# A change to a kernel

A Trainium2 kernel in Tile for eight cores. Each change is traced through the code before it is run; then its result is given, and at the end why.

## The inputs

From the reference program:

~~~python
kernel_name = 'mk_flamingo_gated_d1_seqx_r2_437b8b'
~~~

The reference program's inputs, by name, type and shape, before any split over the cores:

~~~text
x: bfloat16 [8, 1024, 512]
ctx_768: bfloat16 [8, 1024, 384]
g_xattn: bfloat16 [1]
g_ffn: bfloat16 [1]
L0_xattn_Wq: bfloat16 [512, 512]
L0_xattn_Wk: bfloat16 [384, 512]
L0_xattn_Wv: bfloat16 [384, 512]
L0_xattn_Wo: bfloat16 [512, 512]
L0_xattn_bo: bfloat16 [512]
L0_ffn_Wq: bfloat16 [512, 512]
L0_ffn_bq: bfloat16 [512]
L0_ffn_Wk: bfloat16 [512, 512]
L0_ffn_bk: bfloat16 [512]
L0_ffn_Wv: bfloat16 [512, 512]
L0_ffn_bv: bfloat16 [512]
L0_ffn_Wp: bfloat16 [512, 512]
L0_ffn_bp: bfloat16 [512]
L0_ffn_Wr: bfloat16 [15, 512]
L0_ffn_br: bfloat16 [15]
L0_ffn_Ws: bfloat16 [2, 512]
L0_ffn_bs: bfloat16 [2]
L0_ffn_temperature: bfloat16 [16, 1, 1]
L0_ffn_query_embedding: bfloat16 [16, 1, 32]
~~~

## The kernel

This version passes the check below. Parts that the changes do not touch are left out, as marked.

~~~python
from concourse import bass, mybir
from concourse.masks import make_identity
BF = mybir.dt.bfloat16
F32 = mybir.dt.float32
I32 = mybir.dt.int32
AF = mybir.ActivationFunctionType
ALU = mybir.AluOpType
AX = mybir.AxisListType
GROUPS = [list(range(8))]
LN_EPS = 1e-5
F_SHIFT = -28.0
R_LO = 1e-30
# ... lines 13 to 16 left out
def exact_path(tc, ins, out):
    nc = tc.nc
    V, S, T, G, SP = nc.vector, nc.scalar, nc.tensor, nc.gpsimd, nc.sync
    gd = nc.dram_tensor("gath_exact", [8, 128, 4096], BF)
    def bcast(ap, p=128):
        return ap.unsqueeze(0).to_broadcast([p] + list(ap.shape))
    with tc.sbuf_pool(name="ec", bufs=1) as ec, tc.sbuf_pool(name="ew", bufs=2) as ew, \
            tc.psum_pool(name="es", bufs=2) as es, tc.psum_pool(name="et", bufs=1) as et, \
            tc.psum_pool(name="em", bufs=2) as em:
        def load(nm, shape, src, tag=None):
# ... lines 27 to 33 left out
        x_sb = load("e_x", [128, 8, 512], ins["x"][0].rearrange("(t p) d -> p t d", p=128))
        c_sb = load("e_c", [128, 8, 384], ins["ctx_768"][0].rearrange("(t p) d -> p t d", p=128))
        ident = ec.tile([128, 128], BF, name="e_id")
        make_identity(nc, ident[:])
        nhalf = ec.tile([128, 16], F32, name="e_nh")
        V.memset(nhalf[:], -0.5)
        g2 = ec.tile([128, 2], BF, name="e_g2")
        SP.dma_start(out=g2[:, 0:1], in_=bcast(ins["g_xattn"][:]))
        SP.dma_start(out=g2[:, 1:2], in_=bcast(ins["g_ffn"][:]))
# ... lines 43 to 54 left out
        def tpose(dst, srcs, p=128):
# ... lines 56 to 62 left out
        def norm_T(dst, src):
            for t in range(8):
                st = ew.tile([128, 6], F32, name="e_st")
                mv = ew.tile([128, 2], F32, name="e_mv")
                V.bn_stats(st[:], src[:, t, :])
                V.bn_aggr(mv[:], st[:])
                rs = ew.tile([128, 1], F32, name="e_rs")
                G.tensor_scalar(rs[:], mv[:, 1:2], 1.0, LN_EPS, op0=ALU.mult, op1=ALU.add)
                G.tensor_tensor(rs[:], rs[:], nhalf[:, 0:1], op=ALU.pow)
                xn = ew.tile([128, 512], BF, name="e_xn")
# ... lines 73 to 88 left out
        def attend(dst, qT, kT, v, nh, hd, scale):
            for t in range(8):
                for h in range(nh):
                    r0, ct = (h * hd) % 128, (h * hd) // 128
# ... lines 93 to 106 left out
                    for k in range(8):
                        T.matmul(o[:, 0:hd], pT[:, k, :], v[:, k, h * hd:(h + 1) * hd], start=k == 0, stop=k == 7)
                    V.tensor_scalar(dst[:, t, h * hd:(h + 1) * hd], o[:, 0:hd], sm[:], None, op0=ALU.mult)
        cT = ec.tile([128, 3, 1024], BF, name="e_cT")
        xT = ec.tile([128, 4, 1024], BF, name="e_xT")
        qT = ec.tile([128, 4, 1024], BF, name="e_qT")
        kT = ec.tile([128, 4, 1024], BF, name="e_kT")
        v = ec.tile([128, 8, 512], BF, name="e_v")
        o = ec.tile([128, 8, 512], BF, name="e_o")
        x2 = ec.tile([128, 8, 512], F32, name="e_x2")
        rows_T(cT, c_sb, 3)
        norm_T(xT, x_sb)
        cols(qT, load_w("L0_xattn_Wq", 4), 4, xT)
        cols(kT, load_w("L0_xattn_Wk", 3), 3, cT)
        rows(cT, load_w("L0_xattn_Wv", 3), 3, lambda t, p: V.tensor_copy(v[:, t, :], p[:]))
        attend(o, qT, kT, v, 8, 64, 64 ** -0.5)
        rows_T(xT, o, 4)
        bo = load_b("L0_xattn_bo", ins["L0_xattn_bo"][:], 512)
        def add_x(t, p):
            V.tensor_tensor(x2[:, t, :], p[:], bo[:], op=ALU.add)
            V.scalar_tensor_tensor(x2[:, t, :], x2[:, t, :], tg[:, 0:1], x_sb[:, t, :], op0=ALU.mult, op1=ALU.add)
        rows(xT, load_w("L0_xattn_Wo", 4), 4, add_x)
        norm_T(xT, x2)
        def load_wT(nm):
            w = load_w(nm, 4)
            wT = ec.tile([128, 4, 512], BF, name="e_wT", tag="wT")
            for it in range(4):
                tpose(wT[:, it, :].rearrange("p (a o) -> p a o", a=4), [w[:, a, it * 128:(it + 1) * 128] for a in range(4)])
            return wT
        bias = {n: load_b(f"L0_ffn_{n}", ins[f"L0_ffn_{n}"][:], 512) for n in ("bq", "bk", "bv", "bp")}
        qe = load_b("L0_ffn_query_embedding", ins["L0_ffn_query_embedding"][:, 0, :].flatten(), 512)
        def heads(ap):
            return ap.rearrange("p (h d) -> p h d", d=32)
        def q_row(t, p):
            q = ew.tile([128, 512], F32, name="e_q")
            V.tensor_tensor(q[:], p[:], bias["bq"][:], op=ALU.add)
            sq = ew.tile([128, 512], F32, name="e_sq")
            V.tensor_tensor(sq[:], q[:], q[:], op=ALU.mult)
            n = ew.tile([128, 16], F32, name="e_n")
            V.tensor_reduce(n[:], heads(sq[:]), axis=AX.X, op=ALU.add)
            G.tensor_tensor(n[:], n[:], nhalf[:], op=ALU.pow)
            V.tensor_tensor(heads(q[:]), heads(q[:]), n[:].unsqueeze(2).to_broadcast([128, 16, 32]), op=ALU.mult)
            V.tensor_tensor(o[:, t, :], q[:], qe[:], op=ALU.add)
        rows(xT, load_wT("L0_ffn_Wq"), 4, q_row)
        rows_T(qT, o, 4)
        def k_row(t, p):
            q = ew.tile([128, 512], F32, name="e_q")
            V.tensor_tensor(q[:], p[:], bias["bk"][:], op=ALU.add)
            V.tensor_tensor(heads(o[:, t, :]), heads(q[:]), sp[:].unsqueeze(2).to_broadcast([128, 16, 32]), op=ALU.mult)
        rows(xT, load_wT("L0_ffn_Wk"), 4, k_row)
        rows_T(kT, o, 4)
        rows(xT, load_wT("L0_ffn_Wv"), 4, lambda t, p: V.tensor_tensor(v[:, t, :], p[:], bias["bv"][:], op=ALU.add))
        attend(o, qT, kT, v, 16, 32, 1.0)
        rows_T(xT, o, 4)
        wrs = ec.tile([17, 512], BF, name="e_wrs")
        SP.dma_start(out=wrs[0:15, :], in_=ins["L0_ffn_Wr"][:, :])
        SP.dma_start(out=wrs[15:17, :], in_=ins["L0_ffn_Ws"][:, :])
        brs = ec.tile([128, 17], BF, name="e_brs")
        SP.dma_start(out=brs[:, 0:15], in_=bcast(ins["L0_ffn_br"][:]))
        SP.dma_start(out=brs[:, 15:17], in_=bcast(ins["L0_ffn_bs"][:]))
# ... lines 167 to 169 left out
        def gate(t, p):
# ... lines 171 to 177 left out
            V.tensor_scalar(e[:, 0:15], l[:, 0:15], m8[:, 0:1], None, op0=ALU.subtract)
            V.tensor_scalar(e[:, 15:18], m8[:, 0:3], m8[:, 0:1], None, op0=ALU.subtract)
            V.tensor_scalar(e[:, 18:20], l[:, 15:17], m2[:], None, op0=ALU.subtract)
            S.activation(e[:], e[:], AF.Exp)
# ... lines 182 to 185 left out
            V.reciprocal(sm[:, 0:2], sm[:, 0:2])
# ... lines 187 to 194 left out
        for t in range(8):
            p = em.tile([128, 512], F32, name="e_pj")
            for i in range(4):
                T.matmul(p[:, 0:17], xT[:, i, t * 128:(t + 1) * 128], wrsT[:, i, :], start=i == 0, stop=i == 3)
            gate(t, p)
        def fin(t, p):
            q = ew.tile([128, 512], F32, name="e_q")
            V.scalar_tensor_tensor(q[:], p[:], g[:, t:t + 1], bias["bp"][:], op0=ALU.mult, op1=ALU.add)
            V.scalar_tensor_tensor(o[:, t, :], q[:], tg[:, 1:2], x2[:, t, :], op0=ALU.mult, op1=ALU.add)
        rows(xT, load_wT("L0_ffn_Wp"), 4, fin)
        with tc.collective(replica_groups=GROUPS, shared_outs=[gd[:, :, :]], sems=1) as cc:
            (recv,) = cc.sems
            inc = cc.remote_dma_broadcast_einops(gd[:, :, :], o[:].rearrange("p t c -> p (t c)"),
                                                 remote_sem=recv, repeat="R p f -> S R p f")
            cc.wait_inc(recv, inc, acquire=[gd[:, :, :]])
        for r in range(8):
            SP.dma_start(out=out[r, :, :].rearrange("(t p) d -> p t d", p=128),
                         in_=gd[r, :, :].rearrange("p (t d) -> p t d", d=512))
# ... lines 213 to 229 stand in the diff
    c_d = ins["ctx_768"][0]
    from contextlib import ExitStack
    with ExitStack() as es:
        cst = es.enter_context(tc.sbuf_pool(name="cst", bufs=1))
# ... lines 234 to 241 stand in the diff
            turn[kind] += 1
# ... lines 243 to 259 stand in the diff
        wT = [cst.tile([128, 4, 512], BF, name=f"wT{i}") for i in range(4)]
        wrsT = cst.tile([128, 4, 17], BF, name="wrsT")
        wrs = cst.tile([17, 512], BF, name="wrs")
        ident = cst.tile([128, 128], BF, name="ident")
        ones = cst.tile([128, 128], BF, name="ones")
        bo_b = cst.tile([128, 512], BF, name="bo_b")
        bq_b = cst.tile([128, 512], BF, name="bq_b")
        bv_b = cst.tile([128, 512], BF, name="bv_b")
        bp_b = cst.tile([128, 512], BF, name="bp_b")
        qe_b = cst.tile([128, 512], BF, name="qe_b")
# ... lines 270 to 278 stand in the diff
        tg = cst.tile([128, 2], F32, name="tg")
        nhalf = cst.tile([128, 4], F32, name="nhalf")
        rr = cst.tile([128, 192], F32, name="rr")
        rx = rr[:, 0:64].rearrange("p (c a q h) -> p c a q h", c=4, a=4, q=2)
        rf = rr[:, 64:192].rearrange("p (c a q h) -> p c a q h", c=4, a=4, q=2)
        def bcast(ap, p=128):
# ... lines 285 to 315 stand in the diff
        SP.dma_start(out=wrs[0:15, :], in_=ins["L0_ffn_Wr"][:, :])
# ... lines 317 to 322 stand in the diff
        G.memset(vx[:, :, :, 64:65], 1.0)
        G.memset(vf[:, :, :, 32:33], 1.0)
        def transpose4(dst, srcs, eng=None):
            n = len(srcs)
            p = bank("mm", [128, 4, 128], BF)
            for i, s in enumerate(srcs):
                T.transpose(p[:, i, :], s, ident[:])
            if eng is S:
                S.copy(dst, p[:, 0:n, :])
# ... lines 332 to 376 stand in the diff
        def wrs_transpose():
            p = bank("mm", [128, 4, 18], BF)
            for i in range(4):
                T.transpose(p[:, i, 0:17], wrs[:, i * 128:(i + 1) * 128], ident[0:17, 0:17])
            V.tensor_copy(wrsT[:], p[:, :, 0:17])
# ... lines 382 to 387 stand in the diff
                for j in range(2):
                    kt = 2 * kp + k
                    T.matmul(s[:, j, k, :], kT[64 * j:64 * j + 64, pr, kt * 128:(kt + 1) * 128],
                             qT[64 * j:64 * j + 64, pr, c * 256:(c + 1) * 256],
                             start=True, stop=True, skip_group_check=True)
            p = pp.tile([128, 2, 2, 256], BF, name="p")
            S.activation(p[:], s[:], AF.Exp, scale=64 ** -0.5)
            P[("x", c, pr, kp)] = p
# ... lines 396 to 402 stand in the diff
            for k in range(2):
                for j in range(2):
                    for q in range(2):
                        T.matmul(a[:, q, j, :], p[:, j, k, q * 128:(q + 1) * 128], vx[:, 2 * kp + k, 2 * pr + j, 0:65],
                                 start=kp == 0 and k == 0 and j == 0 and q == 0, stop=kp == 3 and k == 1,
                                 skip_group_check=True)
            if kp == 3:
                r = rx[:, c, pr]
# ... lines 411 to 436 stand in the diff
                    for q in range(2):
                        T.matmul(a[:, q, 2 * u + j, :], p[:, j, k, q * 128:(q + 1) * 128],
                                 vf[:, 2 * kp + k, 4 * Q + 2 * u + j, 0:33],
# ... lines 440 to 459 stand in the diff
            transpose4(oT[t][:], [o[:, t % 2, i * 128:(i + 1) * 128] for i in range(4)])
        def xp2(t):
            p = bank("mm", [128, 512], F32)
            o = oT.pop(t)
# ... lines 464 to 475 stand in the diff
                ct = 2 * cp + j
                for i in range(4):
                    T.matmul(p[:, j, :], wT[0][:, i, ct * 128:(ct + 1) * 128], late["ynT"][:, i, c * 256:(c + 1) * 256],
                             start=i == 0, stop=i == 3, skip_group_check=True)
            for j in range(2):
                ct = 2 * cp + j
                V.tensor_scalar(fkT[:, ct, c * 256:(c + 1) * 256], p[:, j, :], bk_f[:, ct:ct + 1], spk[:, ct:ct + 1],
                                op0=ALU.add, op1=ALU.mult)
        def f_v(t):
            p = bank("mm", [128, 512], F32)
            for i in range(4):
                T.matmul(p[:], late["ynT"][:, i, t * 128:(t + 1) * 128], wT[1][:, i, :], start=i == 0, stop=i == 3)
            V.tensor_tensor(vf[:, t, :, 0:32], p[:].rearrange("p (h d) -> p h d", d=32),
                            bv_b[:].rearrange("p (h d) -> p h d", d=32), op=ALU.add)
        qrow = {}
# ... lines 491 to 504 stand in the diff
            y = wk.tile([128, 32], F32, name="qy")
            u = wk.tile([128, 32], F32, name="qu")
            h = wk.tile([128, 32], F32, name="qh")
            V.tensor_scalar(u[:].bitcast(I32), a[:].bitcast(I32), 1, None, op0=ALU.logical_shift_right)
            V.tensor_scalar(y[:].bitcast(I32), u[:].bitcast(I32), -1.0, float(0x5F3759DF), op0=ALU.mult, op1=ALU.add)
            V.tensor_scalar(h[:], a[:], -0.5, None, op0=ALU.mult)
            for _ in range(3):
                V.tensor_tensor(u[:], y[:], y[:], op=ALU.mult)
# ... lines 513 to 519 stand in the diff
                G.tensor_tensor(qb[:], m[:], qe_b[:], op=ALU.add)
                qrow[(c, i)] = qb
        def f_q3(t):
            qb = qrow.pop((t // 2, t % 2))
            if t == 0:
                late["fqT"] = cst.tile([128, 4, 1024], BF, name="fqT", tag="A")
            transpose4(late["fqT"][:, :, t * 128:(t + 1) * 128], [qb[:, k * 128:(k + 1) * 128] for k in range(4)])
        hT = {}
        def fp0(c, Q):
            if Q == 0:
                hT[c] = wk.tile([128, 2, 4, 128], BF, name="hT")
            p = bank("mm", [128, 4, 128], BF)
            for i in range(2):
                T.transpose(p[:, i, :], osb[("f", c)][:, i, Q * 128:(Q + 1) * 128], ident[:])
            V.tensor_copy(hT[c][:, :, Q, :], p[:, 0:2, :])
        gt = {}
        def fp1(c):
            lg = bank("mm", [128, 2, 17], F32)
            for i in range(2):
                for k in range(4):
                    T.matmul(lg[:, i, :], hT[c][:, i, k, :], wrsT[:, k, :], start=i == 0 and k == 0, stop=k == 3,
                             skip_group_check=True)
            n = 2
            ls = wk.tile([128, n, 17], F32, name="ls")
            V.tensor_tensor(ls[:], lg[:], brs_b[:].unsqueeze(1).to_broadcast([128, n, 17]), op=ALU.add)
            e = wk.tile([128, n, 20], F32, name="e")
            m8 = wk.tile([128, n, 8], F32, name="m8")
            m2 = wk.tile([128, n], F32, name="m2")
            for i in range(n):
                V.max(m8[:, i, :], ls[:, i, 0:15])
            V.tensor_tensor(m2[:], ls[:, :, 15], ls[:, :, 16], op=ALU.max)
            V.tensor_tensor(e[:, :, 0:15], ls[:, :, 0:15], m8[:, :, 0:1].to_broadcast([128, n, 15]), op=ALU.subtract)
# ... lines 552 to 561 stand in the diff
            V.tensor_reduce(sm[:, :, 2], e[:, :, 15:18], axis=AX.X, op=ALU.add)
            rc = wk.tile([128, n, 2], F32, name="rc")
            V.reciprocal(rc[:], sm[:, :, 0:2])
            sw = wk.tile([128, n, 2], F32, name="sw")
            V.tensor_tensor(sw[:], e[:, :, 18:20], rc[:, :, 1:2].to_broadcast([128, n, 2]), op=ALU.mult)
            g = wk.tile([128, n], F32, name="g")
            gs = wk.tile([128, n], F32, name="gs")
# ... lines 569 to 572 left out
            V.tensor_tensor(g[:], g[:], gs[:], op=ALU.add)
            V.tensor_scalar(g[:], g[:], 2.0, tg[:, 1:2], op0=ALU.mult, op1=ALU.mult)
            gt[c] = g
            gt[("res", c)] = wk.tile([128, 2, 512], BF, name="res")
        def fp3(c, i):
            p = bank("mm", [128, 512], F32)
            for k in range(4):
# ... lines 580 to 600 stand in the diff
        flag = fl.tile([128, 1], I32, name="flag")
        flags = fl.tile([128, 8, 1], I32, name="flags")
        fsum = fl.tile([128, 1], I32, name="fsum")
        def in_range(lo, hi, k):
            V.tensor_scalar(okm[:, lo:hi], rr[:, lo:hi], R_LO, None, op0=ALU.is_ge)
            V.scalar_tensor_tensor(okm[:, lo:hi], rr[:, lo:hi], R_HI, okm[:, lo:hi], op0=ALU.is_le, op1=ALU.mult)
            V.tensor_reduce(cnt[:, k:k + 1], okm[:, lo:hi], axis=AX.X, op=ALU.add)
        def share_flag():
            V.tensor_tensor(cntb[:], cnt[:, 0:1], cnt[:, 1:2], op=ALU.add)
            p = bank("mm", [128, 1], F32)
            T.matmul(p[:], ones[:], cntb[:], start=True, stop=True)
            V.tensor_scalar(flag[:], p[:], float(128 * 192) - 0.5, None, op0=ALU.is_lt)
            with tc.collective(replica_groups=GROUPS, shared_outs=[flags[:]], sems=1) as cc:
                (recv,) = cc.sems
                inc = cc.remote_dma_broadcast_einops(flags[:], flag[:], remote_sem=recv, repeat="R p f -> S p R f")
# ... lines 616 to 627 stand in the diff
            V.tensor_scalar(tg[:], tg[:], -2.0, 1.0, op0=ALU.mult, op1=ALU.add)
# ... lines 629 to 753 stand in the diff
~~~

## The check

Each version is built for the chip and then run in the instruction-level simulator with its race detector on. The run must end, and the outputs must be finite and agree with the reference within bounds. A version can fail by a data race, a semaphore race, a deadlock, NaN or inf, wrong values, a read of memory that it has not written, or a refusal by the build. The simulator fills memory that was never written with NaN and refuses most reads of bytes that still belong to an earlier tile. Tile gives a tile its slot at its first write; tiles of one tag take their slots in the order in which the code first writes them, while other ready work may be reordered; a deadlock over slots is found when the kernel is built.

## Change 1, to the kernel above

~~~diff
--- before.py
+++ after.py
@@ -213,17 +213,11 @@
 def kernel(tc, ins, outs):
     nc = tc.nc
     out = outs[0]
-    V, S, T, G, SP = nc.vector, nc.scalar, nc.tensor, nc.gpsimd, nc.sync
-    x_d = ins["x"][0]
-    c_d = ins["ctx_768"][0]
-    sizes = [2, 2, 2, 1, 1]
-    gath = [nc.dram_tensor(f"gath{i}", [8, 128, 512 * n], BF) for i, n in enumerate(sizes)]
-    from contextlib import ExitStack
     with tc.sbuf_pool(name="fl", bufs=1) as fl:
-        bad = main_path(tc, ins, out, gath, fl)
+        bad = main_path(tc, ins, out, fl)
     with tc.If(bad != 0):
         exact_path(tc, ins, out)
-def main_path(tc, ins, out, gath, fl):
+def main_path(tc, ins, out, fl):
     nc = tc.nc
     V, S, T, G, SP = nc.vector, nc.scalar, nc.tensor, nc.gpsimd, nc.sync
     x_d = ins["x"][0]
@@ -234,8 +228,8 @@
         wk = es.enter_context(tc.sbuf_pool(name="wk", bufs=2))
         pp = es.enter_context(tc.sbuf_pool(name="pp", bufs=10))
         ps = es.enter_context(tc.psum_pool(name="ps", bufs=1))
-        ring = {"s": [0, 2], "av": [6, 4], "mm": [7, 5]}
-        turn = {"s": 0, "av": 0, "mm": 0}
+        ring = {"s": [0, 2], "ax": [6, 4], "af": [4], "mm": [7, 5]}
+        turn = {"s": 0, "ax": 0, "af": 0, "mm": 0}
         def bank(kind, shape, dt):
             r = ring[kind]
             b = r[turn[kind] % len(r)]
@@ -243,17 +237,17 @@
             n = "x".join(str(v) for v in shape[1:]) + ("b" if dt == BF else "")
             nm = f"{kind}{b}_{n}"
             return ps.tile(shape, dt, name=nm, tag=nm, offset=b * 2048)
-        x_sb = cst.tile([128, 8, 512], BF, name="x_sb")
+        x_sb = cst.tile([128, 8, 512], BF, name="x_sb", tag="G0")
         x2 = cst.tile([128, 8, 512], F32, name="x2")
         c_sb = cst.tile([128, 8, 384], BF, name="c_sb", tag="A")
         cT = cst.tile([128, 3, 1024], BF, name="cT", tag="Y")
-        xnT = cst.tile([128, 4, 1024], BF, name="xnT")
+        xnT = cst.tile([128, 4, 1024], BF, name="xnT", tag="G1")
         wq = cst.tile([128, 4, 512], BF, name="wq", tag="B")
         wkk = cst.tile([128, 3, 512], BF, name="wkk")
         wv = cst.tile([128, 3, 512], BF, name="wv")
         wo = cst.tile([128, 4, 512], BF, name="wo")
-        qT = cst.tile([128, 4, 1024], BF, name="qT")
-        kT = cst.tile([128, 4, 1024], BF, name="kT")
+        qT = cst.tile([128, 4, 1024], BF, name="qT", tag="G2")
+        kT = cst.tile([128, 4, 1024], BF, name="kT", tag="G3")
         vx = cst.tile([128, 8, 8, 66], BF, name="vx")
         fkT = cst.tile([128, 4, 1024], BF, name="fkT")
         vf = cst.tile([128, 8, 16, 34], BF, name="vf")
@@ -270,9 +264,9 @@
         brs_b = cst.tile([128, 17], BF, name="brs_b")
         bk_c = cst.tile([128, 4], BF, name="bk_c")
         bk_f = cst.tile([128, 4], F32, name="bk_f")
-        tm_c = cst.tile([128, 4], BF, name="tm_c")
+        tm_r = cst.tile([128, 16], BF, name="tm_r")
         spk = cst.tile([128, 4], F32, name="spk")
-        sp1 = cst.tile([128, 4], F32, name="sp1")
+        sp1 = cst.tile([128, 16], F32, name="sp1")
         bps = cst.tile([128, 512], F32, name="bps")
         bos = cst.tile([128, 512], F32, name="bos")
         g2 = cst.tile([128, 2], BF, name="g2")
@@ -285,31 +279,29 @@
             return ap.unsqueeze(0).to_broadcast([p] + list(ap.shape))
         SP.dma_start(out=x_sb[:, 0, :], in_=x_d[0:128, :])
         S.dma_start(out=x_sb[:, 1, :], in_=x_d[128:256, :])
-        with nc.allow_non_contiguous_dma(reason="tiny per-partition parameters"):
-            tv = ins["L0_ffn_temperature"][:, 0, 0].rearrange("(t g) -> g t", g=4)
-            for g in range(4):
-                G.dma_start(out=tm_c[g * 32:(g + 1) * 32, :], in_=tv[g:g + 1, :].to_broadcast([32, 4]))
-            G.dma_start(out=g2[:, 0:1], in_=bcast(ins["g_xattn"][:]))
-            G.dma_start(out=g2[:, 1:2], in_=bcast(ins["g_ffn"][:]))
-            G.dma_start(out=bk_c[:], in_=ins["L0_ffn_bk"][:].rearrange("(t p) -> p t", p=128))
-        SP.dma_start(out=c_sb[:, 0:4, :], in_=c_d[0:512, :].rearrange("(t p) c -> p t c", p=128))
+        SP.dma_start(out=tm_r[:], in_=bcast(ins["L0_ffn_temperature"][:, 0, 0]))
+        S.dma_start(out=c_sb[:, 0:2, :], in_=c_d[0:256, :].rearrange("(t p) c -> p t c", p=128))
+        SP.dma_start(out=g2[:, 0:1], in_=bcast(ins["g_xattn"][:]))
+        SP.dma_start(out=g2[:, 1:2], in_=bcast(ins["g_ffn"][:]))
+        SP.dma_start(out=c_sb[:, 2:4, :], in_=c_d[256:512, :].rearrange("(t p) c -> p t c", p=128))
         S.dma_start(out=wkk[:], in_=ins["L0_xattn_Wk"][:, :].rearrange("(a p) o -> p a o", p=128))
         SP.dma_start(out=wq[:], in_=ins["L0_xattn_Wq"][:, :].rearrange("(a p) o -> p a o", p=128))
-        S.dma_start(out=c_sb[:, 4:8, :], in_=c_d[512:1024, :].rearrange("(t p) c -> p t c", p=128))
+        SP.dma_start(out=c_sb[:, 4:8, :], in_=c_d[512:1024, :].rearrange("(t p) c -> p t c", p=128))
         SP.dma_start(out=wv[:], in_=ins["L0_xattn_Wv"][:, :].rearrange("(a p) o -> p a o", p=128))
         SP.dma_start(out=x_sb[:, 2:4, :], in_=x_d[256:512, :].rearrange("(t p) c -> p t c", p=128))
-        SP.dma_start(out=x_sb[:, 4:8, :], in_=x_d[512:1024, :].rearrange("(t p) c -> p t c", p=128))
         wraw = []
         def load_raw(nm):
-            w = wk.tile([128, 4, 512], BF, name="wraw", bufs=3)
+            w = wk.tile([128, 4, 512], BF, name="wraw", bufs=2)
             SP.dma_start(out=w[:], in_=ins[nm][:, :].rearrange("(a p) i -> p a i", p=128))
             wraw.append(w)
         load_raw("L0_ffn_Wk")
+        load_raw("L0_ffn_Wq")
         SP.dma_start(out=wo[:], in_=ins["L0_xattn_Wo"][:, :].rearrange("(a p) o -> p a o", p=128))
         SP.dma_start(out=bo_b[:], in_=bcast(ins["L0_xattn_bo"][:]))
+        with nc.allow_non_contiguous_dma(reason="tiny per-partition parameters"):
+            SP.dma_start(out=bk_c[:], in_=ins["L0_ffn_bk"][:].rearrange("(t p) -> p t", p=128))
         SP.dma_start(out=bp_b[:], in_=bcast(ins["L0_ffn_bp"][:]))
-        for nm in ("L0_ffn_Wq", "L0_ffn_Wv", "L0_ffn_Wp"):
-            load_raw(nm)
+        SP.dma_start(out=x_sb[:, 4:8, :], in_=x_d[512:1024, :].rearrange("(t p) c -> p t c", p=128))
         SP.dma_start(out=bq_b[:], in_=bcast(ins["L0_ffn_bq"][:]))
         SP.dma_start(out=qe_b[:], in_=bcast(ins["L0_ffn_query_embedding"][:, 0, :].flatten()))
         SP.dma_start(out=bv_b[:], in_=bcast(ins["L0_ffn_bv"][:]))
@@ -317,6 +309,8 @@
         SP.dma_start(out=wrs[15:17, :], in_=ins["L0_ffn_Ws"][:, :])
         SP.dma_start(out=brs_b[:, 0:15], in_=bcast(ins["L0_ffn_br"][:]))
         SP.dma_start(out=brs_b[:, 15:17], in_=bcast(ins["L0_ffn_bs"][:]))
+        load_raw("L0_ffn_Wv")
+        load_raw("L0_ffn_Wp")
         make_identity(nc, ident[:])
         V.memset(nhalf[:], -0.5)
         V.memset(ones[:], 1.0)
@@ -332,45 +326,56 @@
             else:
                 V.tensor_copy(dst, p[:, 0:n, :])
         xn = {}
-        def ln_rows(src, key):
-            st = wk.tile([128, 6], F32, name="st", bufs=4)
-            mv = wk.tile([128, 2], F32, name="mv", bufs=4)
-            rs = wk.tile([128, 1], F32, name="rs", bufs=4)
-            V.bn_stats(st[:], src)
-            V.bn_aggr(mv[:], st[:])
-            G.tensor_scalar(rs[:], mv[:, 1:2], 1.0, LN_EPS, op0=ALU.mult, op1=ALU.add)
-            G.tensor_tensor(rs[:], rs[:], nhalf[:, 0:1], op=ALU.pow)
-            xn[key] = wk.tile([128, 512], BF, name="xn", bufs=4)
-            V.tensor_scalar(xn[key][:], src, mv[:, 0:1], rs[:], op0=ALU.subtract, op1=ALU.mult)
-        def ln_T(dst, t, key, eng=None):
-            v = xn.pop(key)
-            transpose4(dst[:, :, t * 128:(t + 1) * 128], [v[:, i * 128:(i + 1) * 128] for i in range(4)], eng)
-        def x_ln(t):
-            ln_rows(x_sb[:, t, :], ("x", t))
+        def ln_a(src, c, key):
+            mv = wk.tile([128, 2, 2], F32, name="mv", bufs=3)
+            rs = wk.tile([128, 2], F32, name="rs", bufs=3)
+            for i in range(2):
+                st = wk.tile([128, 6], F32, name="st", bufs=4)
+                V.bn_stats(st[:], src[:, 2 * c + i, :])
+                V.bn_aggr(mv[:, i, :], st[:])
+            G.tensor_scalar(rs[:], mv[:, :, 1], 1.0, LN_EPS, op0=ALU.mult, op1=ALU.add)
+            G.tensor_tensor(rs[:], rs[:], nhalf[:, 0:2], op=ALU.pow)
+            xn[(key, c)] = (mv, rs)
+        def ln_b(src, c, key):
+            mv, rs = xn.pop((key, c))
+            for i in range(2):
+                v = wk.tile([128, 512], BF, name="xn", bufs=4)
+                V.tensor_scalar(v[:], src[:, 2 * c + i, :], mv[:, i, 0:1], rs[:, i:i + 1], op0=ALU.subtract, op1=ALU.mult)
+                xn[(key, c, i)] = v
+        def ln_c(dst, c, i, key):
+            v = xn.pop((key, c, i))
+            t = 2 * c + i
+            transpose4(dst[:, :, t * 128:(t + 1) * 128], [v[:, k * 128:(k + 1) * 128] for k in range(4)])
+        def x_lna(c):
+            ln_a(x_sb, c, "x")
+        def x_lnb(c):
+            ln_b(x_sb, c, "x")
+        def x_lnc(c):
+            for i in range(2):
+                ln_c(xnT, c, i, "x")
+        def x_res(t):
             G.tensor_tensor(x2[:, t, :], x_sb[:, t, :], bos[:], op=ALU.add)
-        def x_lnT(t):
-            ln_T(xnT, t, ("x", t))
         def ctx_tile(t, eng=None):
             transpose4(cT[:, :, t * 128:(t + 1) * 128], [c_sb[:, t, i * 128:(i + 1) * 128] for i in range(3)], eng)
-        def x_q(cp, c, eng=None):
+        def x_q(ct0, n, c, eng=None):
             p = bank("mm", [128, 2, 256], F32)
-            for j in range(2):
-                ct = 2 * cp + j
+            for j in range(n):
+                ct = ct0 + j
                 for i in range(4):
                     T.matmul(p[:, j, :], wq[:, i, ct * 128:(ct + 1) * 128], xnT[:, i, c * 256:(c + 1) * 256],
                              start=i == 0, stop=i == 3, skip_group_check=True)
-            (S.copy if eng is S else V.tensor_copy)(qT[:, 2 * cp:2 * cp + 2, c * 256:(c + 1) * 256], p[:])
+            (S.copy if eng is S else V.tensor_copy)(qT[:, ct0:ct0 + n, c * 256:(c + 1) * 256], p[:, 0:n, :])
         def x_k(ct, c, eng=None):
             p = bank("mm", [128, 512], F32)
             for i in range(3):
                 T.matmul(p[:], wkk[:, i, ct * 128:(ct + 1) * 128], cT[:, i, c * 512:(c + 1) * 512],
                          start=i == 0, stop=i == 2)
             (S.copy if eng is S else V.tensor_copy)(kT[:, ct, c * 512:(c + 1) * 512], p[:])
-        def x_v(t):
+        def x_v(t, eng=None):
             p = bank("mm", [128, 512], F32)
             for i in range(3):
                 T.matmul(p[:], cT[:, i, t * 128:(t + 1) * 128], wv[:, i, :], start=i == 0, stop=i == 2)
-            V.tensor_copy(vx[:, t, :, 0:64], p[:].rearrange("p (h d) -> p h d", d=64))
+            (S.copy if eng is S else V.tensor_copy)(vx[:, t, :, 0:64], p[:].rearrange("p (h d) -> p h d", d=64))
         def w_transpose(wi, it):
             transpose4(wT[wi][:, it, :].rearrange("p (a o) -> p a o", a=4),
                        [wraw[(0, 2, 1, 3)[wi]][:, ot, it * 128:(it + 1) * 128] for ot in range(4)])
@@ -382,6 +387,7 @@
         P = {}
         acc = {}
         osb = {}
+        late = {}
         def x_s(c, pr, kp):
             s = bank("s", [128, 2, 2, 256], F32)
             for k in range(2):
@@ -396,7 +402,7 @@
         def x_av(c, pr, kp):
             p = P.pop(("x", c, pr, kp))
             if kp == 0:
-                acc["x"] = bank("av", [128, 2, 2, 65], F32)
+                acc["x"] = bank("ax", [128, 2, 2, 65], F32)
                 if pr == 0:
                     osb[("x", c)] = wk.tile([128, 2, 512], BF, name="osx")
             a = acc["x"]
@@ -411,26 +417,29 @@
                 V.reciprocal(r, a[:, :, :, 64])
                 V.tensor_tensor(osb[("x", c)][:, :, pr * 128:(pr + 1) * 128].rearrange("p q (h d) -> p q h d", d=64),
                                 a[:, :, :, 0:64], r.unsqueeze(3).to_broadcast([128, 2, 2, 64]), op=ALU.mult)
-        def f_s(c, Q, kp):
-            ss = [bank("s", [128, 2, 2, 256], F32) for _ in range(2)]
+        def f_s(c, Q, kp, us):
+            ss = {u: bank("s", [128, 2, 2, 256], F32) for u in us}
             for k in range(2):
-                for j in range(4):
-                    kt = 2 * kp + k
-                    T.matmul(ss[j // 2][:, j % 2, k, :], fkT[32 * j:32 * j + 32, Q, kt * 128:(kt + 1) * 128],
-                             late["fqT"][32 * j:32 * j + 32, Q, c * 256:(c + 1) * 256],
-                             start=True, stop=True, skip_group_check=True, tile_position=(32 * j, 0))
-            for u in range(2):
+                for u in us:
+                    for h in range(2):
+                        j, kt = 2 * u + h, 2 * kp + k
+                        T.matmul(ss[u][:, h, k, :], fkT[32 * j:32 * j + 32, Q, kt * 128:(kt + 1) * 128],
+                                 late["fqT"][32 * j:32 * j + 32, Q, c * 256:(c + 1) * 256],
+                                 start=True, stop=True, skip_group_check=True, tile_position=(32 * j, 0))
+            for u in us:
                 p = pp.tile([128, 2, 2, 256], BF, name="p")
                 S.activation(p[:], ss[u][:], AF.Exp, bias=F_SHIFT)
                 P[("f", c, Q, kp, u)] = p
-        def f_av(c, Q, kp, u, first, last, mode):
+        def f_av(c, Q, kp, u):
+            split = c < 2
             p = P.pop(("f", c, Q, kp, u))
+            first, last = split or kp == 0, split or kp == 3
             if first and u == 0:
-                acc["f"] = bank("av", [128, 2, 4, 33], F32)
+                acc["f"] = bank("af", [128, 2, 4, 33], F32)
                 if Q == 0 and kp == 0:
+                    osb[("f", c)] = wk.tile([128, 2, 512], BF, name="osf")
                     if c == 0:
-                        late["part"] = cst.tile([128, 4, 264], F32, name="part", tag="B")
-                    osb[("f", c)] = wk.tile([128, 2, 512], BF, name="osf")
+                        late["part"] = cst.tile([128, 2, 4, 264], F32, name="part", tag="B")
             a = acc["f"]
             for k in range(2):
                 for j in range(2):
@@ -440,20 +449,20 @@
                                  start=first and u == 0 and k == 0 and j == 0 and q == 0,
                                  stop=last and k == 1, skip_group_check=True)
             if last and u == 1:
-                pv = late["part"][:, Q].rearrange("p (q h d) -> p q h d", q=2, h=4)
-                if mode == "save":
-                    V.tensor_copy(pv, a[:])
-                    return
                 src = a[:]
-                if mode == "add":
-                    V.tensor_tensor(pv, pv, a[:], op=ALU.add)
+                if split:
+                    pv = late["part"][:, c, Q].rearrange("p (q h d) -> p q h d", q=2, h=4)
+                    if kp == 0:
+                        V.tensor_copy(pv, a[:])
+                    else:
+                        V.tensor_tensor(pv, pv, a[:], op=ALU.add)
                     src = pv
-                r = rf[:, c, Q]
-                V.reciprocal(r, src[:, :, :, 32])
-                V.tensor_tensor(osb[("f", c)][:, :, Q * 128:(Q + 1) * 128].rearrange("p q (h d) -> p q h d", d=32),
-                                src[:, :, :, 0:32], r.unsqueeze(3).to_broadcast([128, 2, 4, 32]), op=ALU.mult)
+                if kp == 3:
+                    r = rf[:, c, Q]
+                    V.reciprocal(r, src[:, :, :, 32])
+                    V.tensor_tensor(osb[("f", c)][:, :, Q * 128:(Q + 1) * 128].rearrange("p q (h d) -> p q h d", d=32),
+                                    src[:, :, :, 0:32], r.unsqueeze(3).to_broadcast([128, 2, 4, 32]), op=ALU.mult)
         oT = {}
-        late = {}
         def xp1(t):
             o = osb[("x", t // 2)]
             oT[t] = wk.tile([128, 4, 128], BF, name="oT", bufs=3)
@@ -464,12 +473,16 @@
             for i in range(4):
                 T.matmul(p[:], o[:, i, :], wo[:, i, :], start=i == 0, stop=i == 3)
             V.scalar_tensor_tensor(x2[:, t, :], p[:], tg[:, 0:1], x2[:, t, :], op0=ALU.mult, op1=ALU.add)
-            ln_rows(x2[:, t, :], ("y", t))
-            G.tensor_tensor(x2[:, t, :], x2[:, t, :], bps[:], op=ALU.add)
+        def y_lna(c):
+            ln_a(x2, c, "y")
+        def y_lnb(c):
+            ln_b(x2, c, "y")
         def xp3(t):
             if t == 0:
                 late["ynT"] = cst.tile([128, 4, 1024], BF, name="ynT", tag="Y")
-            ln_T(late["ynT"], t, ("y", t))
+            ln_c(late["ynT"], t // 2, t % 2, "y")
+        def x_bp(t):
+            G.tensor_tensor(x2[:, t, :], x2[:, t, :], bps[:], op=ALU.add)
         def f_k(cp, c):
             p = bank("mm", [128, 2, 256], F32)
             for j in range(2):
@@ -491,14 +504,18 @@
         def f_q1(t):
             c, i = t // 2, t % 2
             if i == 0:
-                qrow[c] = [wk.tile([128, 2, 512], F32, name="qr"), wk.tile([128, 32], F32, name="qs")]
+                qrow[c] = [wk.tile([128, 2, 512], F32, name="qr", bufs=1), wk.tile([128, 32], F32, name="qs")]
             qr, qs = qrow[c]
             p = bank("mm", [128, 512], F32)
             for k in range(4):
                 T.matmul(p[:], late["ynT"][:, k, t * 128:(t + 1) * 128], wT[2][:, k, :], start=k == 0, stop=k == 3)
             V.tensor_tensor(qr[:, i, :], p[:], bq_b[:], op=ALU.add)
-            sq = wk.tile([128, 512], F32, name="sq")
+            sq = wk.tile([128, 512], F32, name="sq", bufs=3)
             G.tensor_tensor(sq[:], qr[:, i, :], qr[:, i, :], op=ALU.mult)
+            qrow[(c, i, "sq")] = sq
+        def f_q1b(t):
+            c, i = t // 2, t % 2
+            qs, sq = qrow[c][1], qrow.pop((c, i, "sq"))
             V.tensor_reduce(qs[:, i * 16:(i + 1) * 16], sq[:].rearrange("p (h d) -> p h d", d=32), axis=AX.X, op=ALU.add)
         def f_q2(c):
             qr, a = qrow[c]
@@ -513,7 +530,7 @@
                 V.tensor_tensor(u[:], u[:], h[:], op=ALU.mult)
                 V.scalar_tensor_tensor(y[:], u[:], 1.5, y[:], op0=ALU.add, op1=ALU.mult)
             for i in range(2):
-                m = wk.tile([128, 512], F32, name="sq")
+                m = wk.tile([128, 512], F32, name="sq", bufs=3)
                 G.tensor_tensor(m[:].rearrange("p (h d) -> p h d", d=32), qr[:, i, :].rearrange("p (h d) -> p h d", d=32),
                                 y[:, i * 16:(i + 1) * 16].unsqueeze(2).to_broadcast([128, 16, 32]), op=ALU.mult)
                 qb = wk.tile([128, 512], BF, name="qb", bufs=4)
@@ -552,10 +569,11 @@
             V.tensor_tensor(e[:, :, 15:18], m8[:, :, 0:3], m8[:, :, 0:1].to_broadcast([128, n, 3]), op=ALU.subtract)
             V.tensor_tensor(e[:, :, 18:20], ls[:, :, 15:17], m2[:].unsqueeze(2).to_broadcast([128, n, 2]), op=ALU.subtract)
             gt[c] = e
+        def fp1e(c):
+            S.activation(gt[c][:], gt[c][:], AF.Exp)
         def fp2(c):
             n = 2
             e = gt[c]
-            S.activation(e[:], e[:], AF.Exp)
             sm = wk.tile([128, n, 3], F32, name="sm")
             V.tensor_reduce(sm[:, :, 0], e[:, :, 0:15], axis=AX.X, op=ALU.add)
             V.tensor_reduce(sm[:, :, 1], e[:, :, 18:20], axis=AX.X, op=ALU.add)
@@ -580,21 +598,15 @@
                 T.matmul(p[:], hT[c][:, i, k, :], wT[3][:, k, :], start=k == 0, stop=k == 3)
             V.scalar_tensor_tensor(gt[("res", c)][:, i, :], p[:], gt[c][:, i:i + 1], x2[:, 2 * c + i, :],
                                    op0=ALU.mult, op1=ALU.add)
-        def send(gi, c, lo, hi):
-            gd = gath[gi]
-            with tc.collective(replica_groups=GROUPS, shared_outs=[gd[:, :, :]], sems=1) as cc:
+        def send(c, i):
+            t = 2 * c + i
+            gd = cst.tile([128, 8, 512], BF, name=f"gd{t}", tag=f"G{t % 4}")
+            with tc.collective(replica_groups=GROUPS, shared_outs=[gd[:]], sems=1) as cc:
                 (recv,) = cc.sems
-                inc = cc.remote_dma_broadcast_einops(
-                    gd[:, :, :], gt[("res", c)][:, lo:hi, :].rearrange("p t c -> p (t c)"),
-                    remote_sem=recv, repeat="R p f -> S R p f")
-                cc.wait_inc(recv, inc, acquire=[gd[:, :, :]])
-            r0 = (2 * c + lo) * 128
-            for r in range(0, 8, 2):
-                for t in range(hi - lo):
-                    eng = SP if (r // 2) % 2 == 0 else G
-                    eng.dma_start(
-                        out=out[r:r + 2, r0 + t * 128:r0 + (t + 1) * 128, :].rearrange("r p d -> p r d"),
-                        in_=gd[r:r + 2, :, t * 512:(t + 1) * 512].rearrange("r p d -> p r d"))
+                inc = cc.remote_dma_broadcast_einops(gd[:], gt[("res", c)][:, i, :], remote_sem=recv,
+                                                     repeat="R p f -> S p R f")
+                cc.wait_inc(recv, inc, acquire=[gd[:]])
+            SP.dma_start(out=out[:, t * 128:(t + 1) * 128, :].rearrange("r p d -> p r d"), in_=gd[:])
         cnt = fl.tile([128, 3], F32, name="cnt")
         cntb = fl.tile([128, 1], BF, name="cntb")
         okm = fl.tile([128, 192], F32, name="okm")
@@ -616,12 +628,16 @@
                 cc.wait_inc(recv, inc, acquire=[flags[:]])
             V.tensor_reduce(fsum[:], flags[:, :, 0], axis=AX.X, op=ALU.max)
         def params():
-            V.scalar_tensor_tensor(sp1[:], tm_c[:], -1.0, tm_c[:], op0=ALU.mult, op1=ALU.min)
+            V.scalar_tensor_tensor(sp1[:], tm_r[:], -1.0, tm_r[:], op0=ALU.mult, op1=ALU.min)
             S.activation(sp1[:], sp1[:], AF.Exp)
             S.activation(sp1[:], sp1[:], AF.Ln, bias=1.0)
             S.activation(tg[:], g2[:], AF.Exp, scale=2.0)
-            V.scalar_tensor_tensor(spk[:], tm_c[:], 0.0, sp1[:], op0=ALU.max, op1=ALU.add)
-            V.tensor_scalar(spk[:], spk[:], 32.0 ** -0.5, None, op0=ALU.mult)
+        def params2():
+            V.scalar_tensor_tensor(sp1[:], tm_r[:], 0.0, sp1[:], op0=ALU.max, op1=ALU.add)
+            for g in range(4):
+                V.tensor_scalar(spk[32 * g:32 * g + 32, :],
+                                sp1[32 * g:32 * g + 32, :].rearrange("p (t g) -> p t g", g=4)[:, :, g],
+                                32.0 ** -0.5, None, op0=ALU.mult)
             V.tensor_copy(bk_f[:], bk_c[:])
             V.tensor_scalar(tg[:], tg[:], 1.0, None, op0=ALU.add)
             V.reciprocal(tg[:], tg[:])
@@ -629,125 +645,133 @@
         def scaled_biases():
             V.tensor_scalar(bos[:], bo_b[:], tg[:, 0:1], None, op0=ALU.mult)
             V.tensor_scalar(bps[:], bp_b[:], tg[:, 1:2], None, op0=ALU.mult)
+        xs = [(c, pr, kp) for c in range(4) for pr in range(4) for kp in range(4)]
+        fu = [(c, Q, kp, u) for c, kps in ((0, (0,)), (0, (1,)), (1, (0,)), (1, (1,)))
+              for kp in kps for Q in range(4) for u in range(2)]
+        units = [("x",) + v for v in xs[:32]]
+        for i in range(32):
+            units.append(("x",) + xs[32 + i])
+            units.append(("f",) + fu[i])
+        quads = [(c, Q, kp) for kp in (2, 3) for c in range(2) for Q in range(4)]
+        quads += [(c, Q, kp) for c in range(2, 4) for Q in range(4) for kp in range(4)]
+        bgx, bgf = {}, {}
+        def at(i, *tasks):
+            bgx.setdefault(i, []).extend(tasks)
+        def af(i, *tasks):
+            bgf.setdefault(i, []).extend(tasks)
+        at(0, (ctx_tile, 4, S), (ctx_tile, 5, S), (x_q, 1, 1, 0), (ctx_tile, 6, S), (ctx_tile, 7, S), (x_k, 0, 1, S))
+        at(1, (x_k, 1, 0, S), (x_v, 0))
+        at(2, (x_v, 1), (x_v, 2, S), (x_q, 2, 2, 0))
+        at(3, (x_k, 1, 1, S), (x_v, 3))
+        at(4, (x_v, 4), (x_k, 2, 0, S))
+        at(5, (x_v, 5, S), (x_v, 6), (params2,))
+        at(6, (x_k, 2, 1, S), (x_v, 7), (x_lna, 1))
+        at(7, (x_lnb, 1), (x_k, 3, 0, S), (scaled_biases,))
+        at(8, (x_lnc, 1), (x_res, 0), (x_res, 1))
+        at(9, (x_k, 3, 1, S))
+        at(10, (x_q, 0, 2, 1))
+        at(12, (x_q, 2, 2, 1))
+        for it in range(4):
+            at(11 + it, (w_transpose, 0, it))
+            at(14 + it, (w_transpose, 2, it))
+            at(26 + it, (w_transpose, 1, it))
+            af(9 + it, (w_transpose, 3, it))
+        af(13, (wrs_transpose,))
+        at(14, (x_res, 2)); at(16, (x_res, 3)); at(32, (x_res, 4)); at(34, (x_res, 5)); at(52, (x_res, 6)); at(54, (x_res, 7))
+        at(22, (x_lna, 2)); at(24, (x_lnb, 2)); at(25, (x_lnc, 2)); at(27, (x_q, 0, 2, 2)); at(29, (x_q, 2, 2, 2))
+        at(44, (x_lna, 3)); at(46, (x_lnb, 3)); at(48, (x_lnc, 3)); at(52, (x_q, 0, 2, 3)); at(54, (x_q, 2, 2, 3))
+        for c, b, add in ((0, 18, at), (1, 34, at), (2, 65, at), (3, 0, af)):
+            h = 1 if add is at else 0
+            add(b, (xp1, 2 * c), (xp1, 2 * c + 1))
+            add(b + 1, (xp2, 2 * c))
+            add(b + 1 + h, (xp2, 2 * c + 1), (y_lna, c))
+            add(b + 2 + 2 * h, (y_lnb, c))
+            add(b + 3 + 2 * h, (xp3, 2 * c), (xp3, 2 * c + 1))
+            add(b + 4 + 3 * h, (f_k, 0, c))
+            add(b + 4 + 4 * h, (f_k, 1, c))
+            add(b + 6 + 5 * h, (x_bp, 2 * c))
+            add(b + 7 + 5 * h, (x_bp, 2 * c + 1))
+        def q_tasks(add, b, c, g):
+            add(b, (f_q1, 2 * c))
+            add(b + g, (f_q1, 2 * c + 1))
+            add(b + 2 * g, (f_q1b, 2 * c))
+            add(b + 3 * g, (f_q1b, 2 * c + 1), (f_q2, c))
+            add(b + 6 * g, (f_q3, 2 * c), (f_q3, 2 * c + 1))
+        q_tasks(at, 24, 0, 1)
+        q_tasks(at, 54, 1, 1)
+        q_tasks(af, 5, 2, 1)
+        q_tasks(af, 18, 3, 1)
+        at(31, (f_v, 0)); at(32, (f_v, 1)); at(45, (f_v, 2)); at(47, (f_v, 3))
+        at(78, (f_v, 4)); at(80, (f_v, 5)); af(5, (f_v, 6)); af(6, (f_v, 7))
+        def post_tasks(b, c):
+            af(b, (fp1, c)); af(b + 1, (fp1e, c)); af(b + 2, (fp2, c))
+            af(b + 3, (fp3, c, 0)); af(b + 4, (fp3, c, 1), (send, c, 0)); af(b + 5, (send, c, 1))
+        post_tasks(15, 0)
+        post_tasks(22, 1)
+        post_tasks(35, 2)
+        af(40, (in_range, 0, 160, 0))
         EP = mybir.EngineType
-        with tc.manual_schedule(engines={EP.PE, EP.Activation}):
-            ln_rows(x_sb[:, 0, :], ("x", 0))
-            ln_rows(x_sb[:, 1, :], ("x", 1))
+        with tc.manual_schedule(engines={EP.PE, EP.Activation, EP.DVE, EP.Pool}):
+            x_lna(0)
             params()
-            for t in range(4):
-                ctx_tile(t, S)
-            x_lnT(0)
-            x_lnT(1)
+            ctx_tile(0, S)
+            ctx_tile(1, S)
+            x_lnb(0)
+            ctx_tile(2, S)
+            ctx_tile(3, S)
+            x_lnc(0)
             x_k(0, 0, S)
-            x_q(0, 0)
-            xs = [(c, pr, kp) for c in range(4) for pr in range(4) for kp in range(4)]
-            fs = [(0, Q, kp) for Q in range(4) for kp in range(2)]
-            fs += [(0, Q, kp) for Q in range(4) for kp in range(2, 4)]
-            fs += [(c, Q, kp) for c in range(1, 4) for Q in range(4) for kp in range(4)]
-            bgx, bgf = {}, {}
-            def at(i, fn, *a):
-                bgx.setdefault(i, []).append((fn, a))
-            def af(i, fn, *a):
-                bgf.setdefault(i, []).append((fn, a))
-            at(0, ctx_tile, 4); at(0, ctx_tile, 5); at(0, ctx_tile, 6); at(0, ctx_tile, 7); at(0, x_k, 0, 1)
-            at(1, x_k, 1, 0); at(2, x_v, 0); at(2, x_v, 1); at(3, x_k, 1, 1); at(3, x_q, 1, 0)
-            at(4, x_v, 2); at(4, x_v, 3); at(5, x_k, 2, 0); at(5, x_v, 4); at(6, x_v, 5); at(6, x_k, 2, 1)
-            at(7, x_v, 6); at(7, x_v, 7); at(8, x_k, 3, 0); at(9, x_k, 3, 1)
-            at(7, scaled_biases)
-            at(8, x_ln, 2); at(9, x_ln, 3); at(11, x_lnT, 2); at(11, x_lnT, 3)
-            at(12, x_q, 0, 1); at(14, x_q, 1, 1)
-            for t in range(2):
-                at(12 + t, lambda t=t: G.tensor_tensor(x2[:, t, :], x_sb[:, t, :], bos[:], op=ALU.add))
-            for j in range(4):
-                at(16 + 2 * j, x_ln, 4 + j); at(18 + 2 * j, x_lnT, 4 + j)
-            at(26, x_q, 0, 2); at(27, x_q, 1, 2)
-            at(28, x_q, 0, 3); at(29, x_q, 1, 3)
-            for it in range(4):
-                at(12 + it, w_transpose, 0, it)
-                at(22 + it, w_transpose, 2, it)
-                at(36 + it, w_transpose, 1, it)
-                at(44 + it, w_transpose, 3, it)
-            at(48, wrs_transpose)
-            for c in range(3):
-                b = 16 * c + 20
-                for i in range(2):
-                    t = 2 * c + i
-                    at(b + 2 * i, xp1, t); at(b + 1 + 2 * i, xp2, t); at(b + 4 + 2 * i, xp3, t)
-                at(b + 8, f_k, 0, c); at(b + 9, f_k, 1, c)
-            for i in range(2):
-                at(32 + i, f_q1, i)
-                at(44 + i, f_q3, i)
-            at(35, f_q2, 0)
-            for t in range(4):
-                at(50 + 2 * t, f_v, t)
-            for i in range(2):
-                t = 6 + i
-                af(i, xp1, t); af(i, xp2, t); af(2 + i, xp3, t)
-            af(4, f_k, 0, 3); af(5, f_k, 1, 3)
-            for t in range(4, 8):
-                af(t + 2, f_v, t)
-            for c in range(1, 4):
-                b = {1: 6, 2: 20, 3: 34}[c]
-                if c == 1:
-                    b = 10 - 4
-                for i in range(2):
-                    af(b + i, f_q1, 2 * c + i)
-                    af(b + 6 + i, f_q3, 2 * c + i)
-                af(b + 3, f_q2, c)
-            for c in range(3):
-                b = 16 * (c + 1) + 3
-                af(b, fp1, c); af(b + 2, fp2, c)
-                af(b + 3, fp3, c, 0); af(b + 4, fp3, c, 1)
-                af(b + 5, send, c, c, 0, 2)
-            af(60, in_range, 0, 64 + 96, 0)
+            x_q(0, 1, 0)
+            def score(n):
+                un = units[n]
+                if un[0] == "x":
+                    x_s(*un[1:])
+                else:
+                    f_s(un[1], un[2], un[3], (un[4],))
             pend = []
-            def do_av(st):
-                if st[0] == "x":
-                    x_av(*st[1:])
-                    return
-                c, Q, kp, u = st[1:]
-                if c == 0:
-                    f_av(c, Q, kp, u, kp % 2 == 0, kp % 2 == 1, "save" if kp < 2 else "add")
-                else:
-                    f_av(c, Q, kp, u, kp == 0, kp == 3, "plain")
-            x_s(*xs[0])
-            for i, st in enumerate(xs):
-                if i + 1 < len(xs):
-                    x_s(*xs[i + 1])
-                pend.append(("x",) + st)
-                if len(pend) > 1 and i >= 5:
-                    do_av(pend.pop(0))
-                if len(pend) > 1 and i >= 8:
-                    do_av(pend.pop(0))
-                for fn, a in bgx.get(i, []):
+            def do_av():
+                un = pend.pop(0)
+                (x_av if un[0] == "x" else f_av)(*un[1:])
+            score(0)
+            for i, un in enumerate(units):
+                if i == 32:
+                    ring["ax"] = [6]
+                if i + 1 < len(units):
+                    score(i + 1)
+                pend.append(un)
+                if len(pend) > 1 and i >= 6:
+                    do_av()
+                if len(pend) > 1 and i >= 9:
+                    do_av()
+                for fn, *a in bgx.get(i, []):
                     fn(*a)
             while pend:
-                do_av(pend.pop(0))
-            ring.update(s=[0, 2, 4], av=[6], mm=[7])
-            f_s(*fs[0])
-            for i, st in enumerate(fs):
-                if i + 1 < len(fs):
-                    f_s(*fs[i + 1])
-                for u in range(2):
-                    pend.append(("f",) + st + (u,))
+                do_av()
+            ring.update(s=[0, 2, 4], af=[6], mm=[7])
+            f_s(*quads[0], (0, 1))
+            for i, st in enumerate(quads):
+                if i + 1 < len(quads):
+                    f_s(*quads[i + 1], (0, 1))
+                pend += [("f",) + st + (u,) for u in range(2)]
                 if len(pend) > 2:
-                    for u in range(2):
-                        do_av(pend.pop(0))
-                    pc, pQ, pk = fs[i - 1]
+                    do_av()
+                    do_av()
+                    pc, pQ, pk = quads[i - 1]
                     if pk == 3:
-                        bgf.setdefault(i + 1, []).append((fp0, (pc, pQ)))
-                for fn, a in bgf.get(i, []):
+                        bgf.setdefault(i + 1, []).insert(0, (fp0, pc, pQ))
+                for fn, *a in bgf.get(i, []):
                     fn(*a)
             ring.update(mm=[7, 0, 1, 2, 3])
             while pend:
-                do_av(pend.pop(0))
+                do_av()
             fp0(3, 3)
             fp1(3)
             in_range(160, 192, 1)
             share_flag()
+            fp1e(3)
             fp2(3)
             for i in range(2):
                 fp3(3, i)
-                send(3 + i, 3, i, i + 1)
+                send(3, i)
         bad = nc.values_load(fsum[0:1, 0:1], min_val=0, max_val=1)
     return bad
~~~

### Trace

1. Hunks in order.
- `kernel`/`main_path`: the DRAM `gath` list goes.
- Rings: `"av": [6, 4]` becomes `"ax": [6, 4]` and `"af": [4]`.
- Tags: `x_sb`, `xnT`, `qT`, `kT` get `G0` to `G3`; `wq` stays on `tag="B"`.
- Params: `tm_c` becomes `tm_r` [128, 16]; `sp1` widens; `params` splits off `params2`.
- Loads: DMAs move to SP and S; `wraw` goes from 3 to 2 bufs.
- Layer norm: split into `ln_a`, `ln_b`, `ln_c` over two row tiles; `x_q` takes `ct0, n`.
- `f_s` takes `us`; `f_av` loses `mode`; `part` becomes [128, 2, 4, 264] F32, tag `B`.
- `qr` goes to 1 buf, `sq` to 3; `f_q1b` and `fp1e` are split out.
- `send`: gathers into SBUF tiles `gd{t}` of tag `G{t % 4}`.
- Schedule: 32 `f` units are interleaved with the x units; `manual_schedule` now covers PE, Activation, DVE and Pool.

2. Parameters. Is the per-head scale laid out as before? The old code put head 4t+g on partitions 32g to 32g+31, column t. The new one reads `sp1[32g:32g+32]` viewed as `(t g)` at `[:, :, g]`, element 4t+g, and writes `spk[32g:32g+32, t]`. Input and output start in the same quadrant, and the value matches. `params2` runs at i=5, before the first `f_k` at i=18+4+3=25.

3. Weights with two `wraw` slots. The load order is Wk, Wq, Wv, Wp, so `wraw[(0, 2, 1, 3)[wi]]` still maps wi 0,1,2,3 to Wk, Wv, Wq, Wp. Wv needs Wk's slot, released after `w_transpose(0, 3)` at i=14; it is first used at i=26. Wp needs Wq's slot, released after i=17; it is used from quad 9. The waiting loads come after the other startup loads on SP, so nothing earlier is stuck behind them. No cycle.

4. Layer norm slots. For chunk 1, `x_lna` at 6, `x_lnb` at 7 and `x_lnc` at 8. One chunk takes two of the four `xn` slots and one of the three `mv` and `rs` slots. Each pair is consumed before the next-but-one is made. `nhalf` has 4 columns and `[:, 0:2]` fits.

5. Tags `A` and `Y`. `c_sb` is last read by `ctx_tile(7)` at i=0, and `fqT` is first written by `f_q3(0)` at i=24+6=30. `cT` is last read by `x_k(3, 1)` at i=9, and `ynT` is first written by `xp3(0)` at i=18+3+2=23. In both cases the old tile's last read precedes the new tile's first write.

6. Tags `G0` to `G3`. `x_sb` is last read by `x_res(7)` at i=54; `xnT` by the `x_q` at i=54; `qT` and `kT` by the final x scores. The sends begin in the quads phase, from quad 19. `gd4` follows `gd0` after its output DMA. Both contents are 8192 bytes. The collective names `gd[:]` in `shared_outs` and the DMA out follows `wait_inc(..., acquire=[gd[:]])`. These tags show no inversion; how peers' writes are held off until the slot is free is inside the collective.

7. Tag `B`: `wq`, then `part`. When is `wq` last read? `x_q` reads `wq[:, i, ct * 128:...]`. Its calls are at 10 and 12 (c=1), 27 and 29 (c=2), then `at(52, (x_q, 0, 2, 3))` and `at(54, (x_q, 2, 2, 3))`. The index counts `units`: 32 x units plus 32 pairs, 96 in all, so i=52 and 54 lie inside the interleaved part.

8. When is `part` first written? Units 32 onwards alternate: unit 33 is `fu[0]` = (0, 0, 0, 0), unit 35 is `fu[1]` = (0, 0, 0, 1). `pend` gains one per trip. From i=6 it loses one, from i=9 up to two while its length exceeds 1. After i=5 it holds 6; at i=6, 7, 8 it stays at 6; from i=9 it falls by one each trip, so at i=13 it is 1. Thereafter each trip appends one, pops one. Unit 33 is therefore popped at i=34, unit 35 at i=36.

9. In `f_av(0, 0, 0, 1)`, `split` is true as c=0, `last` is true, and kp == 0 gives `V.tensor_copy(pv, a[:])`. That is the first write of `part`, issued at i=36. The `cst` pool has `bufs=1`, so tag `B` has one slot, and `wq` keeps it until the matmuls at i=54 have read it. The write at i=36 must wait for code issued at i=54.

10. Could reordering free it? DVE is in `manual_schedule`, so the copy holds back later DVE work. Among that is `x_lna(3)` at i=44, whose `V.bn_stats` begins the chain through `x_lnb`, the transposes and the `V.tensor_copy` into `xnT`, which `x_q(·, ·, 3)` needs as its moving operand. So the last `wq` reads wait for DVE work that waits for the slot.

11. PE closes a second path. `f_av(0, 1, 0, 0)`, unit 37 popped at i=38, takes a fresh `bank("af", ...)`. The ring has only bank 4 and the pool `bufs=1`, so its matmuls wait until the copy at i=36 has read the old accumulator. PE is manual as well, and its i=52 and i=54 matmuls come after these. Neither path depends on timing.

12. Did the order before the change differ? There `part` was written only in the `fs` loop, after every x unit, while the last `x_q` was at i=29. The interleaving, with the last `x_q` moved to i=54, reverses the two.

13. Remaining places. `sq` holds at most two live tiles between `f_q1` and `f_q1b`, then two for `m`, with 3 slots. `af(15, (fp1, 0))` for chunk 0: its last quad of c=0 is index 11, popped at trip 12 and transposed by `fp0` at 13, before 15. `x2` is read by `y_lna` and `y_lnb` before `x_bp` alters it (offsets 6 + 5h and up against 2 + 2h). `part` doubles to 8448 bytes while `wraw` and `qr` each give back 4096, so space is not the first concern.

14. Weighing. The only fault found is the inversion on tag `B`: `part` needs a slot at i=36 that `wq` gives up after i=54, with DVE and PE held to program order. It is certain on every schedule and would be met when slots are assigned, before any value is computed. The forecast is a deadlock found by the build.

Verdict before the run: it deadlocks (chance of passing: 3 in 100).

### Result

The version deadlocked.

~~~text
concourse.bass_interp.DeadlockException: Deadlock detected!
Tile part_1239 (needed by I-1299, InstTensorCopy from kernel.py::456) is waiting for a slot of tag 'B' of pool 'cst' (bufs=1); all of that tag's slots are held by wq_114.
Tile af4_2x4x33_1338 (needed by I-1339, InstMatmult from kernel.py::447) is waiting for a slot of tag 'af4_2x4x33' (without tag= or offset=, a tile's tag is its name) of pool 'ps' (bufs=1); all of that tag's slots are held by af4_2x4x33_1237.
If the tiles on a line above must be live at the same time, raise bufs= for their tag or give some of them another tag.
If tiles on the same bytes must be live at the same time, give one of them other bytes, for example with offset= or a larger ring window.
Core 0, ins I-1305, InstTensorScalarPtr from kernel.py::475 deadlocked waiting for instruction I-1299, InstTensorCopy from kernel.py::456 to start in instruction I-1305
Core 0, ins I-1309, InstBNStats from kernel.py::334 deadlocked waiting for instruction I-1305, InstTensorScalarPtr from kernel.py::475 to start in instruction I-1309
Core 0, ins I-1310, InstBNStatsAggregate from kernel.py::335 deadlocked waiting for instruction I-1309, InstBNStats from kernel.py::334 to complete in instruction I-1310
Core 0, ins I-1312, InstBNStats from kernel.py::334 deadlocked waiting for instruction I-1305, InstTensorScalarPtr from kernel.py::475 to complete in instruction I-1312
Core 0, ins I-1312, InstBNStats from kernel.py::334 deadlocked waiting for instruction I-1309, InstBNStats from kernel.py::334 to start in instruction I-1312
Core 0, ins I-1312, InstBNStats from kernel.py::334 deadlocked waiting for instruction I-1310, InstBNStatsAggregate from kernel.py::335 to start in instruction I-1312
Core 0, ins I-1313, InstBNStatsAggregate from kernel.py::335 deadlocked waiting for instruction I-1312, InstBNStats from kernel.py::334 to complete in instruction I-1313
[cut]
~~~

## Trying a fix

Steps 7 to 9, with steps 10 and 11 for the two held queues, found it: part_1239, needed by I-1299 at line 456, waits for tag B of cst, held by wq_114. The af4_2x4x33_1338 line and those from I-1305 to I-1313 follow; the message is cut.

~~~diff
--- before.py
+++ after.py
@@ -439,6 +439,6 @@
                 if Q == 0 and kp == 0:
                     osb[("f", c)] = wk.tile([128, 2, 512], BF, name="osf")
-                    if c == 0:
-                        late["part"] = cst.tile([128, 2, 4, 264], F32, name="part", tag="B")
+                    if split:
+                        late[("part", c)] = cst.tile([128, 4, 264], F32, name=f"part{c}", tag=("P0", "B")[c])
             a = acc["f"]
             for k in range(2):
@@ -452,5 +452,5 @@
                 src = a[:]
                 if split:
-                    pv = late["part"][:, c, Q].rearrange("p (q h d) -> p q h d", q=2, h=4)
+                    pv = late[("part", c)][:, Q].rearrange("p (q h d) -> p q h d", q=2, h=4)
                     if kp == 0:
                         V.tensor_copy(pv, a[:])
~~~

Chunk 0 gets its own slot at i=36. Chunk 1 starts with unit 65; its first copy, from unit 67, is issued at i=68, after the last wq matmuls at i=54. Each half takes 4224 bytes and wq fits in 4096, so the two slots total the former 8448. The risk left is a hidden fault in the new sends or the wider manual schedule; the recounted handovers show none. Chance of passing: 80 in 100.

The patched version passed the check.

The run confirms that splitting `part` by chunk ends the deadlock over tag `B`, and that no second fault stood behind it in this check. `part1` still takes the slot after `wq`, but its first write now comes after the last `wq` reads; the patched version was not run on a chip. The patch cures the fault, with the interleaving kept and the two slots still 8448 bytes together. It gives up only the single tile. A whole `part` under its own tag is another place to mend, at 4096 more bytes, and was not run.

## Why change 1 failed

The `cst` pool has `bufs=1`, so tiles of one tag take turns in a single slot, and a later tile's first write waits for the last read of the earlier one. Where the engines are held to code order, that read must not stand behind the write. Before the change it could not: `part` was written only in the `fs` loop, after every x unit, and the last `x_q` came at i=29. Change 1 issues the first write of `part` at i=36 and the last reads of `wq` at i=54, and DVE and PE, both held to code order, put those reads behind that write.

On a chip. The build stops while the instructions are being ordered, so no program exists and nothing reaches a chip.

The trace in hindsight. The forecast was right. Step 9 decided it, by setting the first write of `part` against the last `wq` reads. The recount of `pend` and of the pops in step 8 agrees with the code. Step 7's list leaves out the earlier chunk 0 calls of `x_q`, on which nothing turns. The passing run of the patched version bears out, for the simulator, what the trace held of `wraw`, `G0` to `G3`, `A` and `Y` and of the `send` buffers, since the patch touches none of their lines.

To carry over. When a change interleaves two phases whose tiles share a one-slot tag, compare the loop index of the old tile's last read with that of the new tile's first write. The read must not stand behind the write, whether by an engine's held order or by data; in straight code, a read that comes first and is the old tile's last access is safe.
